# A change to a kernel

A Trainium2 kernel in Tile for eight cores. Each change is traced through the code before it is run; then its result is given, and at the end why.

## The reference

~~~python
import numpy as np
import jax
import jax.numpy as jnp
def _softmax(x, axis=-1):
    return jax.nn.softmax(x, axis=axis)
def _gelu(x):
    return jax.nn.gelu(x, approximate=True)
def _silu(x):
    return jax.nn.silu(x)
def _sigmoid(x):
    return jax.nn.sigmoid(x)
def _layernorm(x, axis=-1, eps=1e-05):
    m = jnp.mean(x, axis=axis, keepdims=True)
    v = jnp.var(x, axis=axis, keepdims=True)
    return (x - m) / jnp.sqrt(v + eps)
def _scatter_add(tgt, idx, src, axis=0):
    return tgt.at[idx].add(src)
def _segment_sum(src, seg, n):
    return jax.ops.segment_sum(src, seg, n)
kernel_name = 'mk_adaln_d1_jaxref_r4_555c22'
def setup_float32(seed: int=0):
    np.random.seed(seed)
    _w = jnp.asarray
    def _L0_attn_setup():
        import jax, jax.numpy as jnp
        import numpy as np
        N_HEADS = 16
        D_HEAD = 128
        D_MODEL = 512
        MAXLEN = 512
        key = jax.random.key(0)
        ks = jax.random.split(key, 9)
        b, t = (2, 512)
        hd = N_HEADS * D_HEAD
        init = 0.02
        return {'x': jax.random.normal(ks[0], (b, t, D_MODEL), dtype=jnp.float32), 'Wq': jax.random.normal(ks[1], (D_MODEL, hd), dtype=jnp.float32) * init, 'bq': jnp.zeros((hd,), dtype=jnp.float32), 'Wk': jax.random.normal(ks[2], (D_MODEL, hd), dtype=jnp.float32) * init, 'bk': jnp.zeros((hd,), dtype=jnp.float32), 'Wv': jax.random.normal(ks[3], (D_MODEL, hd), dtype=jnp.float32) * init, 'bv': jnp.zeros((hd,), dtype=jnp.float32), 'Wo': jax.random.normal(ks[4], (hd, D_MODEL), dtype=jnp.float32) * init, 'bo': jnp.zeros((D_MODEL,), dtype=jnp.float32)}
    _L0_attn_in = _L0_attn_setup()
    def _L0_ffn_setup():
        import jax, jax.numpy as jnp
        import numpy as np
        B, S, H = (2, 256, 512)
        E, K, F = (8, 2, 352)
        N_SHARED = 2
        FS = F * N_SHARED
        ROUTED_SCALE = 1.0
        def _swiglu_mlp(x, wg, wu, wd):
            return jax.nn.silu(x @ wg.T) * (x @ wu.T) @ wd.T
        key = jax.random.key(0)
        ks = jax.random.split(key, 8)
        def w(k, shape, fan_in):
            return jax.random.normal(k, shape, jnp.float32) * (1.0 / np.sqrt(fan_in))
        return {'hidden_states': jax.random.normal(ks[0], (B, S, H), jnp.float32), 'gate_weight': w(ks[1], (E, H), H), 'w_gate': w(ks[2], (E, F, H), H), 'w_up': w(ks[3], (E, F, H), H), 'w_down': w(ks[4], (E, H, F), F), 'sw_gate': w(ks[5], (FS, H), H), 'sw_up': w(ks[6], (FS, H), H), 'sw_down': w(ks[7], (H, FS), FS)}
    _L0_ffn_in = _L0_ffn_setup()
    _L0_c = _w((lambda *s: np.random.randn(*s).astype(np.float32) * 0.05)(4, 512))
    _L0_wmod = _w((lambda *s: np.random.randn(*s).astype(np.float32) * 0.05)(512, 6 * 512) * 512 ** (-0.5))
    _d = {'L0_attn_x': _L0_attn_in['x'], 'L0_attn_Wq': _L0_attn_in['Wq'], 'L0_attn_bq': _L0_attn_in['bq'], 'L0_attn_Wk': _L0_attn_in['Wk'], 'L0_attn_bk': _L0_attn_in['bk'], 'L0_attn_Wv': _L0_attn_in['Wv'], 'L0_attn_bv': _L0_attn_in['bv'], 'L0_attn_Wo': _L0_attn_in['Wo'], 'L0_attn_bo': _L0_attn_in['bo'], 'L0_ffn_gate_weight': _L0_ffn_in['gate_weight'], 'L0_ffn_w_gate': _L0_ffn_in['w_gate'], 'L0_ffn_w_up': _L0_ffn_in['w_up'], 'L0_ffn_w_down': _L0_ffn_in['w_down'], 'L0_ffn_sw_gate': _L0_ffn_in['sw_gate'], 'L0_ffn_sw_up': _L0_ffn_in['sw_up'], 'L0_ffn_sw_down': _L0_ffn_in['sw_down'], 'L0_c': _L0_c, 'L0_wmod': _L0_wmod}
    _x0 = _d['L0_attn_x']
    _d['L0_attn_x'] = jax.random.normal(jax.random.fold_in(jax.random.key(0), 1), (4, 512, 512), dtype=_x0.dtype)
    del _x0
    return _d
def reference_float32(L0_attn_x, L0_attn_Wq, L0_attn_bq, L0_attn_Wk, L0_attn_bk, L0_attn_Wv, L0_attn_bv, L0_attn_Wo, L0_attn_bo, L0_ffn_gate_weight, L0_ffn_w_gate, L0_ffn_w_up, L0_ffn_w_down, L0_ffn_sw_gate, L0_ffn_sw_up, L0_ffn_sw_down, L0_c, L0_wmod):
    def _L0_attn_ref(x, Wq, bq, Wk, bk, Wv, bv, Wo, bo):
        import jax, jax.numpy as jnp
        import numpy as np
        N_HEADS = 16
        D_HEAD = 128
        D_MODEL = 512
        MAXLEN = 512
        b, t, _ = x.shape
        h, dh = (N_HEADS, D_HEAD)
        scale = 1.0 / np.sqrt(dh).astype(np.float32)
        q = (x @ Wq + bq).reshape(b, h, t, dh)
        k = (x @ Wk + bk).reshape(b, t, h, dh).transpose(0, 2, 3, 1)
        v = (x @ Wv + bv).reshape(b, t, h, dh).transpose(0, 2, 1, 3)
        logits = jnp.einsum('bhtd,bhds->bhts', q, k) * scale
        mask = jnp.triu(jnp.full((t, t), -jnp.inf, dtype=x.dtype), k=1)
        weights = jax.nn.softmax(logits + mask, axis=-1)
        out = jnp.einsum('bhts,bhsd->bhtd', weights, v)
        out = out.transpose(0, 2, 1, 3).reshape(b, t, h * dh)
        return out @ Wo + bo
    def _L0_ffn_ref(hidden_states, gate_weight, w_gate, w_up, w_down, sw_gate, sw_up, sw_down):
        import jax, jax.numpy as jnp
        import numpy as np
        B, S, H = (2, 256, 512)
        E, K, F = (8, 2, 352)
        N_SHARED = 2
        FS = F * N_SHARED
        ROUTED_SCALE = 1.0
        def _swiglu_mlp(x, wg, wu, wd):
            return jax.nn.silu(x @ wg.T) * (x @ wu.T) @ wd.T
        b, s, h = hidden_states.shape
        x = hidden_states.reshape(-1, h)
        T = x.shape[0]
        logits = x.astype(jnp.float32) @ gate_weight.astype(jnp.float32).T
        scores = jax.nn.softmax(logits, axis=-1)
        topk_w, topk_idx = jax.lax.top_k(scores, K)
        topk_w = topk_w / (jnp.sum(topk_w, axis=-1, keepdims=True) + 1e-20)
        topk_w = topk_w * ROUTED_SCALE
        cw = jnp.zeros((T, E), jnp.float32).at[jnp.arange(T)[:, None], topk_idx].add(topk_w)
        g = jax.nn.silu(jnp.einsum('th,efh->tef', x, w_gate)) * jnp.einsum('th,efh->tef', x, w_up)
        expert_out = jnp.einsum('tef,ehf->teh', g, w_down)
        y = jnp.einsum('te,teh->th', cw, expert_out).reshape(b, s, h)
        y = y + _swiglu_mlp(x, sw_gate, sw_up, sw_down).reshape(b, s, h)
        return y
    x = L0_attn_x
    mod = (_silu(L0_c) @ L0_wmod).reshape(L0_c.shape[0], 6, 1, -1)
    sa, ca, ga, sb, cb, gb = (mod[:, 0], mod[:, 1], mod[:, 2], mod[:, 3], mod[:, 4], mod[:, 5])
    ga = (2 * (ga >= 0) - 1) * jnp.maximum(jnp.abs(ga), 0.25)
    gb = (2 * (gb >= 0) - 1) * jnp.maximum(jnp.abs(gb), 0.25)
    h = _layernorm(x, axis=-1) * (1 + ca) + sa
    x = x + ga * _L0_attn_ref(h, L0_attn_Wq, L0_attn_bq, L0_attn_Wk, L0_attn_bk, L0_attn_Wv, L0_attn_bv, L0_attn_Wo, L0_attn_bo)
    h = _layernorm(x, axis=-1) * (1 + cb) + sb
    x = x + gb * _L0_ffn_ref(h, L0_ffn_gate_weight, L0_ffn_w_gate, L0_ffn_w_up, L0_ffn_w_down, L0_ffn_sw_gate, L0_ffn_sw_up, L0_ffn_sw_down)
    return x
_drawn_inputs = setup_float32
def setup_float32(seed=0):
    import zlib
    import numpy as np
    out = dict(_drawn_inputs(seed))
    spreads = {'L0_attn_bq': (0.0, 0.8),
     'L0_attn_bk': (0.0, 0.8),
     'L0_attn_bv': (0.0, 0.309),
     'L0_attn_bo': (0.0, 0.29)}
    factors = {'L0_attn_Wq': 8.0, 'L0_attn_Wk': 8.0, 'L0_attn_Wv': 4.167}
    for name, (base, spread) in spreads.items():
        noise = np.random.default_rng([zlib.crc32(name.encode()), seed]).standard_normal(out[name].shape)
        drawn = base * np.exp(spread * noise) if base else spread * noise
        out[name] = jnp.asarray(drawn.astype(out[name].dtype))
    for name, factor in factors.items():
        out[name] = (out[name] * factor).astype(out[name].dtype)
    return out
def setup_inputs():
    return {k: jnp.asarray(v).astype(jnp.bfloat16) for k, v in setup_float32(0).items()}
def reference(**inputs):
    out = reference_float32(**{k: v.astype(jnp.float32) for k, v in inputs.items()})
    return jax.tree.map(lambda v: v.astype(jnp.bfloat16), out)
~~~

## The kernel

This version passes the check below. Parts that the changes do not touch are left out, as marked.

~~~python
from contextlib import ExitStack
import concourse.bass as bass
from concourse import mybir
from concourse.libnrt import PhysicalAddress, get_dma_mask_from_physical, logical_to_physical_core_id
BF = mybir.dt.bfloat16
F32 = mybir.dt.float32
I32 = mybir.dt.int32
ACT = mybir.ActivationFunctionType
ALU = mybir.AluOpType
AX = mybir.AxisListType
PSUM = bass.MemoryType.PSUM
ALL = [list(range(8))]
MESH = ("core_a", "core_b", "hbm")
P = 128
def phys_of(arm, rank):
    lg = arm.logical - arm.logical % 8 + rank
    return logical_to_physical_core_id(lg, arm.node_id_4, trn_type="TRN2")
def route(arm, rank):
    phys = phys_of(arm, rank)
    pa = PhysicalAddress.from_phys(phys, node_id=arm.node_id_4)
    return dict(pid=pa.pnc, routing_id=pa.rid, dma_engine_mask=get_dma_mask_from_physical(arm.pa.phys, phys))
def engines(arm, src, dst):
    return bin(get_dma_mask_from_physical(phys_of(arm, src), phys_of(arm, dst))).count("1")
def input_shard_spec():
    return {
# ... lines 26 to 40 left out
def kernel(tc, ins, outs):
# ... lines 42 to 44 left out
    wq_d, wk_d, wv_d, wo_d = (ins["L0_attn_" + k] for k in ("Wq", "Wk", "Wv", "Wo"))
    bq_d, bk_d, bv_d, bo_d = (ins["L0_attn_" + k] for k in ("bq", "bk", "bv", "bo"))
    gw_d = ins["L0_ffn_gate_weight"]
    wmod_d, c_d = ins["L0_wmod"], ins["L0_c"]
    pid_s = nc.sync.partition_id()
    pid_v = nc.vector.partition_id()
    pid_g = nc.gpsimd.partition_id()
    SC = 1.0 / (128.0 ** 0.5)
    with ExitStack() as top:
        top.enter_context(tc.manual_schedule())
        pool = lambda name, bufs=1, **k: top.enter_context(tc.tile_pool(name=name, bufs=bufs, **k))
        per = pool("per")
        dram = pool("drm", space=bass.MemoryType.DRAM)
        w8 = pool("w8")
# ... lines 59 to 67 left out
        gu = [[per.tile([P, 8, 2, 440], BF, name="gu%d%d" % (a, z)) for z in range(2)] for a in range(2)]
        wd = per.tile([P, 8, 3, 512], BF, name="wd")
        wdr = dram.tile([8, 56, 512], BF, name="wdr")
        grow = dram.tile([1, 512], F32, name="grow")
        cwr = dram.tile([1, 1024], BF, name="cwr")
        recd = dram.tile([4, 512, 512], BF, name="recd")
        wdc = per.tile([112, 4, 512], BF, name="wdc")
        ident = per.tile([P, P], BF, name="ident")
        maskb = per.tile([P, 512], BF, name="maskb")
        gab = per.tile([P, 512], F32, name="gab")
        gbb = per.tile([P, 512], F32, name="gbb")
        modc = per.tile([P, 16], F32, name="modc")
        col, sg = (per.tile([P, 4], F32, name=nm) for nm in ("col", "sg"))
        hl = per.tile([P, 2, 4], BF, name="hl")
        gwT = per.tile([P, 4, 8], BF, name="gwT")
        sc2 = per.tile([P, 4, 2], BF, name="sc2")
        mh = per.tile([P, 1], F32, name="mh")
        kT = per.tile([P, 8, 512], BF, name="kT")
        vv = per.tile([P, 4, 1024], BF, name="vv")
        kTp = per.tile([P, 8, 512], BF, name="kTp")
        vvp = per.tile([P, 4, 1024], BF, name="vvp")
        qT = per.tile([P, 16, 32, 8], BF, name="qT")
        oT = per.tile([P, 16, 256], BF, name="oT")
        xp = per.tile([P, 2, 512], BF, name="xp")
        bor = per.tile([1, 512], BF, name="bor")
        one1 = per.tile([1, P], BF, name="one1")
        cxs = ExitStack()
        late = []
        def flush():
            while late:
                late.pop(0)()
        class Unit:
            def __init__(self, pr, u):
                self.pr, self.u = pr, u
                self.kk, self.vv = (kT, vv) if pr < 4 else (kTp, vvp)
                self.ib = 1 if u else 0
                self.heads = (2 * pr, 2 * pr + 1) if u == 0 else (2 * pr + u - 1,)
                self.nz = len(self.heads)
                self.w = 512 if u else 256
            def logits(self):
                w = self.w
                self.s = s = pA.tile([P, 512], F32, name="s", tag="a")
                for z, h in enumerate(self.heads):
                    nc.tensor.matmul(s[:, z * w:(z + 1) * w], lhsT=qT[:, h, self.ib * 16:(self.ib + 1) * 16, :].rearrange("p a b -> p (a b)"),
                                     rhs=self.kk[:, h % 8, 0:w], start=True, stop=True)
            def rowmax(self):
                self.nm = sp.tile([P, 2], F32, name="nm", tag="nm")
                w = self.w
                for z in range(self.nz):
                    x = self.s[:, z * w:(z + 1) * w]
                    nc.vector.tensor_tensor_reduce(out=x, in0=x, in1=maskb[:, 512 - w:512], scale=-1.0, scalar=3e38, op0=ALU.add, op1=ALU.min,
                                                   accum_out=self.nm[:, z:z + 1])
            def exps(self):
                self.sm = sp.tile([P, 2], F32, name="sm", tag="sm")
                self.p = px_.tile([P, 512], BF, name="p", tag="p")
                w = self.w
                for z in range(self.nz):
                    nc.scalar.activation(self.p[:, z * w:(z + 1) * w], self.s[:, z * w:(z + 1) * w], ACT.Exp, scale=-1.0, bias=self.nm[:, z:z + 1], accum_out=self.sm[:, z:z + 1])
            def recip(self):
                self.rs = sp.tile([P, 2], F32, name="rs", tag="rs")
                nc.vector.reciprocal(self.rs[:, 0:self.nz], self.sm[:, 0:self.nz])
            def diag(self):
                self.dg = dp.tile([P, 2, P], BF, name="dg", tag="dg")
                for z in range(self.nz):
                    nc.vector.tensor_scalar(out=self.dg[:, z, :], in0=ident[:], scalar1=self.rs[:, z:z + 1], scalar2=None, op0=ALU.mult)
            def turn(self):
                self.t = pT.tile([P, 512], F32, name="t", tag="t")
                self.blocks, at = [], 0
                for q in range(4):
                    f = 64 if (q + 1) * P % self.w == 0 else 0
                    nc.tensor.matmul(self.t[:, at:at + P - f], lhsT=self.p[:, q * P:(q + 1) * P], rhs=self.dg[:, q * P // self.w, f:P], start=True, stop=True)
                    self.blocks.append((f, at, at + P - f))
                    at += P - f
            def turned(self, copy):
                self.ts = px_.tile([P, 448], BF, name="ts", tag="ts")
                n = self.blocks[-1][2]
                copy(self.ts[:, 0:n], self.t[:, 0:n])
            def values(self):
                nsb = self.w // P
                if self.u < 2:
                    Unit.o = pO.tile([P, 2, P], F32, name="o", tag="o")
                for z, h in enumerate(self.heads):
                    for sb in range(nsb):
                        f, a0, a1 = self.blocks[z * nsb + sb]
                        nc.tensor.matmul(Unit.o[:, h % 2, f:P], lhsT=self.vv[:, sb, (h % 8) * P:(h % 8 + 1) * P], rhs=self.ts[:, a0:a1],
                                         start=(sb == 0), stop=(sb == nsb - 1))
            def valued(self):
                if self.u != 1:
                    nc.scalar.copy(oT[:, 2 * self.pr:2 * self.pr + 2, self.ib * P:(self.ib + 1) * P], Unit.o[:])
        with ExitStack() as ph1:
            ppool = lambda name, bufs=1, **k: ph1.enter_context(tc.tile_pool(name=name, bufs=bufs, **k))
            b4 = ppool("b4")
            e = ppool("early")
            cT = e.tile([P, 4], BF, name="cT")
            with nc.allow_non_contiguous_dma(reason="small"):
                nc.scalar.dma_start(out=cT[:], in_=c_d[0].rearrange("(n p) -> p n", p=P))
                bkc = e.tile([P, 8], BF, name="bkc")
                bqc = e.tile([P, 8], BF, name="bqc")
            xs = bab.tile([P, 4, 512], BF, name="xs", tag="bA")
# ... lines 167 to 170 left out
            def load_wm(g, tag):
                w = (bab if tag == "bB" else b4).tile([P, 4, 512], BF, name="wm%d" % g, tag=tag)
                nc.sync.dma_start(out=w[:], in_=wmv[:, :, g * 512:(g + 1) * 512])
                return w
            wm0 = load_wm(0, "bB")
            wm1 = load_wm(1, "bC")
            wk = w8.tile([P, 4, 1024], BF, name="wk", tag="wA")
            wv = w8.tile([P, 4, 1024], BF, name="wv", tag="wB")
            wq = w8.tile([P, 4, 1024], BF, name="wq", tag="wC")
# ... lines 180 to 192 left out
            it = e.tile([P, 1], I32, name="it")
            it2 = e.tile([P, 1], I32, name="it2")
            nc.gpsimd.iota(it[:], pattern=[[0, 1]], base=0, channel_multiplier=1)
            si = e.tile([P, 256], BF, name="si")
# ... lines 197 to 199 left out
            heat = pY.tile([P, 512], F32, name="heat", tag="y")
            def warm(n):
                for _ in range(n):
                    nc.tensor.matmul(heat[:], lhsT=zero[:, 0:P], rhs=zero, start=True, stop=True)
            warm(10)
            cf = e.tile([P, 4], F32, name="cf")
            ce = e.tile([P, 4], F32, name="ce")
            stats = e.tile([P, 4, 6], F32, name="stats")
            mv = e.tile([P, 4, 2], F32, name="mv")
            rstd = e.tile([P, 4], F32, name="rstd")
            xn = b4.tile([P, 4, 512], BF, name="xn", tag="bD")
            hT = e.tile([P, 4, 512], BF, name="hT")
            def mod_parts(w, pool, tag):
                ps = pool.tile([P, 4, 2], F32, name="pmc", tag=tag)
                for m in range(4):
                    for k in range(4):
                        nc.tensor.matmul(ps[:, m, :], lhsT=w[:, k, m * P:(m + 1) * P], rhs=sc2[:, k, :], start=(k == 0), stop=(k == 3))
                return ps
            def mod_cols(w, slot, plus1):
                ps = mod_parts(w, pO, "o")
                dst = modc[:, slot * 4:slot * 4 + 4]
                def evac():
                    nc.vector.tensor_reduce(out=dst, in_=ps[:], axis=AX.X, op=ALU.add)
                    if plus1:
                        nc.vector.tensor_scalar(out=dst, in0=dst, scalar1=plus1, scalar2=None, op0=ALU.add)
                return evac
            def mod_rows(w, dst, half, pool, tag, row=None):
                ps = mod_parts(w, pool, tag)
                def signs():
                    nc.vector.tensor_reduce(out=col[:], in_=ps[:], axis=AX.X, op=ALU.add)
                    nc.vector.tensor_scalar(out=sg[:], in0=col[:], scalar1=0.0, scalar2=0.5, op0=ALU.is_ge, op1=ALU.subtract)
                    nc.vector.scalar_tensor_tensor(out=col[:], in0=col[:], scalar=2.0, in1=sg[:], op0=ALU.mult, op1=ALU.mult)
# ... lines 232 to 246 left out
                bc = pool.tile([P, 512], F32, name="bc", tag=tag)
                for m in range(4):
                    for q in range(2):
                        nc.tensor.matmul(bc[:, m * P:(m + 1) * P], lhsT=hl[:, q, m:m + 1].to_broadcast([P, P]), rhs=ident[:], start=(q == 0), stop=(q == 1))
                late.append(lambda: nc.scalar.copy(dst[:], bc[:]))
                yield
            if True:
                nc.scalar.activation(ce[:], cT[:], ACT.Tanh, scale=0.5)
                nc.gpsimd.tensor_scalar(out=ce[:], in0=ce[:], scalar1=0.5, scalar2=0.5, op0=ALU.mult, op1=ALU.add)
                nc.gpsimd.tensor_tensor(out=cf[:], in0=ce[:], in1=cT[:], op=ALU.mult)
                nc.gpsimd.tensor_copy(sc2[:, :, 0], cf[:])
                nc.gpsimd.tensor_tensor(out=sc2[:, :, 1], in0=cf[:], in1=sc2[:, :, 0], op=ALU.subtract)
                for z in range(2):
                    for n in (2 * z, 2 * z + 1):
# ... lines 261 to 263 left out
                    zz = slice(2 * z, 2 * z + 2)
                    nc.vector.tensor_scalar(out=rstd[:, zz], in0=mv[:, zz, 1], scalar1=1e-5, scalar2=None, op0=ALU.add)
                    nc.gpsimd.tensor_tensor(out=rstd[:, zz], in0=rstd[:, zz], in1=mh[:].to_broadcast([P, 2]), op=ALU.pow)
                warm(6)
                ev = [mod_cols(wm0, 0, 0.0)]
                warm(2)
                ev.append(mod_cols(wm1, 1, 1.0))
                for n in range(4):
                    nc.vector.tensor_scalar(out=xn[:, n, :], in0=xs[:, n, :], scalar1=mv[:, n, 0:1], scalar2=rstd[:, n:n + 1],
                                            op0=ALU.subtract, op1=ALU.mult)
                    if n > 1:
                        ev[n - 2]()
                for hc in range(4):
                    tp = (pT if hc < 2 else pA).tile([P, 512], BF, name="tp", tag="t" if hc < 2 else "a")
                    for n in range(4):
                        nc.tensor.transpose(tp[:, n * P:(n + 1) * P], xn[:, n, hc * P:(hc + 1) * P], ident[:])
                    if hc % 2 == 0:
                        nc.vector.tensor_scalar(out=hT[:, hc, :], in0=tp[:], scalar1=modc[:, 4 + hc:5 + hc], scalar2=modc[:, hc:hc + 1],
                                                op0=ALU.mult, op1=ALU.add)
                    else:
                        nc.scalar.activation(hT[:, hc, :], tp[:], ACT.Identity, bias=modc[:, hc:hc + 1], scale=modc[:, 4 + hc:5 + hc])
                nc.vector.tensor_scalar(out=it2[:], in0=it[:], scalar1=3, scalar2=3, op0=ALU.arith_shift_right, op1=ALU.logical_shift_left)
                tf = e.tile([P, 2], F32, name="tf")
                nc.vector.tensor_tensor(out=it2[:], in0=it2[:], in1=it[:], op=ALU.add)
                nc.vector.tensor_copy(tf[:, 0:1], it2[:])
                nc.vector.tensor_scalar(out=tf[:, 1:2], in0=tf[:, 0:1], scalar1=8.0, scalar2=None, op0=ALU.add)
                tj = e.tile([P, 1], F32, name="tj")
                nc.vector.tensor_copy(tj[:], tf[:, bass.ds(pid_v % 2, 1)])
                nc.vector.tensor_scalar(out=maskb[:, 256:512], in0=si[:], scalar1=tj[:], scalar2=-1e30, op0=ALU.is_gt, op1=ALU.mult)
                with nc.allow_non_contiguous_dma(reason="small"):
                    nc.gpsimd.dma_start(out=bqc[:], in_=bq_d.rearrange("(n p) -> p n", p=P))
                bvb = e.tile([P, 1024], BF, name="bvb")
                nc.gpsimd.dma_start(out=bvb[:], in_=bv_d.rearrange("(o f) -> o f", o=1).to_broadcast([P, 1024]))
                bkf = e.tile([P, 8], F32, name="bkf")
                bqf = e.tile([P, 8], F32, name="bqf")
                bqs = e.tile([P, 8], F32, name="bqs")
                nc.vector.tensor_copy(bkf[:], bkc[:])
                nc.vector.tensor_copy(bqf[:], bqc[:])
                nc.vector.tensor_scalar(out=bqs[:], in0=bqc[:], scalar1=SC, scalar2=None, op0=ALU.mult)
            hTr = e.tile([P, 2, 4, 256], BF, name="hTr")
            jg = pid_g % 2
            nc.gpsimd.tensor_copy(hTr[:, 0], hT[:, :, bass.ds(jg * 256, 256)])
            nc.gpsimd.tensor_copy(hTr[:, 1], hT[:, :, bass.ds(256 - jg * 256, 256)])
            raws = []
            for a in range(2):
                wr, ws = ins["L0_ffn_" + ("w_gate", "w_up")[a]], ins["L0_ffn_" + ("sw_gate", "sw_up")[a]]
                raw = bab.tile([P, 4, 512], BF, name="raw%d" % a, tag="b" + "AB"[a])
                raws.append(raw)
                nc.sync.dma_start(out=raw[:, 0:2, :], in_=wr[0, 0:256].rearrange("(n p) h -> p n h", p=P))
                nc.sync.dma_start(out=raw[0:96, 2, :], in_=wr[0, 256:352])
                nc.sync.dma_start(out=raw[96:128, 2, :], in_=ws[0:32])
                nc.sync.dma_start(out=raw[0:56, 3, :], in_=ws[32:88])
            rawd = b4.tile([P, 4, 512], BF, name="rawd", tag="bC")
            nc.sync.dma_start(out=rawd[:, :, 0:352], in_=ins["L0_ffn_w_down"][0].rearrange("(n p) f -> p n f", p=P))
            nc.sync.dma_start(out=rawd[:, :, 352:440], in_=ins["L0_ffn_sw_down"].rearrange("(n p) f -> p n f", p=P))
            gwr = e.tile([8, 512], BF, name="gwr")
            nc.gpsimd.dma_start(out=gwr[:], in_=gw_d[:, :])
            nc.gpsimd.dma_start(out=bor[:], in_=bo_d.rearrange("(o f) -> o f", o=1))
            xr = x_d[0].rearrange("(i r z) d -> i r z d", i=2, r=16)
            for ib in range(2):
                nc.sync.dma_start(out=xp[:, ib, :], in_=xr[ib][:, bass.ds((pid_s % 2) * 8, 8), :])
            cx = cxs.enter_context(tc.collective(
                replica_groups=ALL, sems=9,
                shared_outs=[kTp[:], vvp[:], wd[:], wdr[:]] + [gu[a][z][:] for a in range(2) for z in range(2)]))
            def swap(i, dst, src):
                for arm in tc.SwitchCoreId([mybir.EngineType.Pool]):
                    to = route(arm, (arm.logical % 8) ^ 1)
                    cx.remote_dma(dst[:].rearrange("p a b -> p (a b)"), src[:].rearrange("p a b -> p (a b)"), remote_sem=cx.sems[i], **to)
            for h in range(8):
                ps = pA.tile([P, 512], F32, name="pk", tag="a")
                for k in (0, 1, 2, 3):
                    nc.tensor.matmul(ps[:], lhsT=wk[:, k, h * P:(h + 1) * P], rhs=hT[:, k, :], start=(k == 0), stop=(k == 3))
                nc.scalar.activation(kT[:, h, :], ps[:], ACT.Identity, bias=bkf[:, h:h + 1])
            wov = wo_d.rearrange("(z n p) f -> z p n f", p=P, z=2)
            wo0 = w8.tile([P, 8, 512], BF, name="wo0", tag="wA")
            nc.sync.dma_start(out=wo0[:], in_=wov[bass.ds(pid_s % 2, 1)].squeeze(0))
            swap(0, kTp, kT)
            waits = []
            def gather_gu(hz, mg, si_):
                for a in range(2):
                    pool, tag = ((pT, "t"), (pT, "t"), (pY, "y"), (pO, "o"))[2 * hz + a]
                    tp = pool.tile([P, 2, 512], BF, name="tp2", tag=tag)
                    for z in range(2):
                        for n in range(4):
                            w = 128 if n < 3 else 56
                            nc.tensor.transpose(tp[:, z, n * P:n * P + w], raws[a][0:w, n, (2 * hz + z) * P:(2 * hz + z + 1) * P], ident[0:w, 0:w])
                    def send(a=a, tp=tp):
                        if a:
                            nc.vector.tensor_copy(mg[:, 2 * a:2 * a + 2], tp[:, :, 0:440])
                        else:
                            nc.scalar.copy(mg[:, 2 * a:2 * a + 2], tp[:, :, 0:440])
                        inc = cx.remote_dma_broadcast_einops(gu[a][hz][:].rearrange("p r k f -> p r (k f)"), mg[:, 2 * a:2 * a + 2].rearrange("p k f -> p (k f)"),
                                                             remote_sem=cx.sems[si_ + a], repeat="R p f -> S p R f")
                        waits.append((cx.sems[si_ + a], inc, gu[a][hz][:]))
                    late.append(send)
                    yield
            def values(n, cc, pool, tag):
                ps = pool.tile([P, 512], F32, name="pv", tag=tag)
                for k in range(4):
                    nc.tensor.matmul(ps[:], lhsT=hT[:, k, n * P:(n + 1) * P], rhs=wv[:, k, cc * 512:(cc + 1) * 512], start=(k == 0), stop=(k == 3))
                late.append(lambda: nc.vector.tensor_tensor(out=vv[:, n, cc * 512:(cc + 1) * 512], in0=ps[:], in1=bvb[:, cc * 512:(cc + 1) * 512], op=ALU.add))
            def queries(half):
                for c2 in range(4):
                    ps = (pA, pY, pO)[half + half * (c2 % 2)].tile([P, 2, 8, 32], F32, name="pq", tag="ayo"[half + half * (c2 % 2)])
                    for z in range(2):
                        cb = 2 * c2 + z
                        for k in range(4):
                            nc.tensor.matmul(ps[:, z].rearrange("p a b -> p (a b)"), lhsT=wq[:, k, cb * P:(cb + 1) * P], rhs=hTr[:, half, k, :],
                                             start=(k == 0), stop=(k == 3))
                    def evac(c2=c2, ps=ps):
                        dst = qT[:, half * 8:half * 8 + 8]
                        for z in range(2):
                            cb = 2 * c2 + z
                            if c2 % 2:
                                nc.vector.tensor_scalar(out=dst[:, :, :, cb], in0=ps[:, z], scalar1=bqf[:, cb:cb + 1], scalar2=SC, op0=ALU.add, op1=ALU.mult)
                            else:
                                nc.scalar.activation(dst[:, :, :, cb], ps[:, z], ACT.Identity, bias=bqs[:, cb:cb + 1], scale=SC)
# ... lines 381 to 384 left out
            mgu0 = b4.tile([P, 4, 440], BF, name="mgu0", tag="bD")
            for _ in gather_gu(0, mgu0, 2):
                flush()
            values(0, 0, pO, "o")
            wo = [wo0[:, h, :] for h in range(8)]
            def landed(i, dst):
                for arm in tc.SwitchCoreId([mybir.EngineType.Pool]):
                    cx.wait_inc(cx.sems[i], bin(route(arm, (arm.logical % 8) ^ 1)["dma_engine_mask"]).count("1"), acquire=[dst[:]])
            def rest():
# ... lines 394 to 396 left out
                landed(0, kTp)
                for i, (n, cc) in enumerate(((2, 0), (3, 0), (2, 1), (3, 1))):
                    values(n, cc, *((pO, "o") if i % 2 else (pY, "y")))
                    yield
                swap(1, vvp, vv)
                wm2 = load_wm(2, "bD")
                mdw = w8.tile([P, 8, 512], BF, name="mdw", tag="wB")
                md = mdw[:, 0:4]
                nc.sync.dma_start(out=mdw[:, 4:8, :], in_=wmv[:, :, 4 * 512:5 * 512])
                wm4 = mdw[:, 4:8]
                for _ in queries(1):
                    yield
                rest.w35 = w35 = w8.tile([P, 8, 512], BF, name="w35", tag="wC")
                nc.sync.dma_start(out=w35[:, 0:4, :], in_=wmv[:, :, 3 * 512:4 * 512])
                wm3 = w35[:, 0:4]
                landed(1, vvp)
                mgu1 = xpool.tile([P, 4, 440], BF, name="mgu1", tag="x2")
                yield from gather_gu(1, mgu1, 4)
                wov1 = wov[bass.ds((pid_s + 1) % 2, 1)].squeeze(0)
                for z in range(2):
                    w = bab.tile([P, 4, 512], BF, name="wo1%d" % z, tag="b" + "AB"[z])
                    nc.sync.dma_start(out=w[:], in_=wov1[:, 4 * z:4 * z + 4, :])
                    wo.extend(w[:, h, :] for h in range(4))
                for n in range(4):
                    w = 128 if n < 3 else 56
                    tp = (pO if n % 2 else pY).tile([P, 512], BF, name="tp3", tag="yo"[n % 2])
                    for z in range(4):
                        nc.tensor.transpose(tp[0:w, z * P:(z + 1) * P], rawd[:, z, n * P:n * P + w], ident[:])
                    late.append(lambda n=n, w=w, tp=tp: nc.vector.tensor_copy(md[0:w, n, :], tp[0:w, :]))
                    if n % 2:
                        yield
# ... lines 428 to 431 left out
                tp = pT.tile([P, 4, 8], BF, name="tpg", tag="t")
                for k in range(4):
                    nc.tensor.transpose(tp[:, k, :], gwr[:, k * P:(k + 1) * P], ident[0:8, 0:8])
                late.append(lambda: nc.vector.tensor_copy(gwT[:], tp[:]))
                yield from mod_rows(wm2, gab, 1.0, pO, "o")
                late.append(mod_cols(wm4, 3, 1.0))
                yield
# ... lines 439 to 442 left out
            NU = len(units)
            def step(k):
                at = lambda i: units[i] if 0 <= i < NU else None
                if at(k + 4):
                    at(k + 4).logits()
                if at(k + 1):
                    at(k + 1).recip()
                if at(k + 2):
                    at(k + 2).exps()
                if at(k + 3):
                    at(k + 3).rowmax()
                if at(k + 1):
                    at(k + 1).diag()
                flush()
                if at(k - 2):
                    at(k - 2).values()
                if at(k):
                    at(k).turn()
                if at(k - 2):
                    at(k - 2).valued()
                if at(k):
                    at(k).turned(nc.scalar.copy if k < 10 or k > 18 or k % 3 else nc.vector.tensor_copy)
            fill = rest()
            HALF = 18
            def project(acc, ib, heads):
                for h in heads:
                    nc.tensor.matmul(acc[:], lhsT=oT[:, h, ib * P:(ib + 1) * P], rhs=wo[h], start=(h == 0), stop=False)
                if 15 in heads:
                    nc.tensor.matmul(acc[:], lhsT=one1[:], rhs=bor[:], start=False, stop=True)
            acc0 = None
            for k in range(-4, HALF + 1):
                if k < 0:
                    next(fill, None)
                step(k)
                if k >= 0:
                    next(fill, None)
                if k >= 11:
                    if acc0 is None:
                        acc0 = pY.tile([P, 512], F32, name="acc0", tag="y")
                    project(acc0, 0, (2 * k - 22, 2 * k - 21))
            for _ in fill:
                flush()
            flush()
        wm5 = rest.w35[:, 4:8]
        nc.sync.dma_start(out=wm5, in_=wmv[:, :, 5 * 512:6 * 512])
        with ExitStack() as ph3:
            ppool = lambda name, bufs=1, **k: ph3.enter_context(tc.tile_pool(name=name, bufs=bufs, reuse_waits="tile", **k))
            F = ppool("ffn")
            g1 = ppool("g1", bufs=3)
            gl = ppool("gl", bufs=29)
            x2 = xpool.tile([P, 2, 512], F32, name="x2", tag="x2")
            guc = F.tile([P, 4, 2, 4, 2, 56], BF, name="guc")
            stats = F.tile([P, 2, 6], F32, name="st2")
            mv = F.tile([P, 2, 2], F32, name="mv2")
            rstd = F.tile([P, 2], F32, name="rstd2")
            xn = F.tile([P, 2, 512], BF, name="xn2")
            h2 = F.tile([P, 4, 256], BF, name="h2")
            cwb = F.tile([P, 2, 8, P], BF, name="cwb")
            def head(ib):
                acc = acc0
                if ib:
                    acc = head.acc
                    yield
                    project(acc, 1, (14, 15))
                    yield
                nc.vector.tensor_tensor(out=x2[:, ib, :], in0=acc[:], in1=gab[:], op=ALU.mult)
                nc.gpsimd.tensor_tensor(out=x2[:, ib, :], in0=x2[:, ib, :], in1=xp[:, ib, :], op=ALU.add)
                yield
                if ib:
                    yield
                nc.vector.bn_stats(out=stats[:, ib, :], in_=x2[:, ib, :])
                if ib:
                    yield
                nc.vector.bn_aggr(out=mv[:, ib, :], in_=stats[:, ib, :])
                nc.vector.tensor_scalar(out=rstd[:, ib:ib + 1], in0=mv[:, ib, 1:2], scalar1=1e-5, scalar2=None, op0=ALU.add)
                nc.gpsimd.tensor_tensor(out=rstd[:, ib:ib + 1], in0=rstd[:, ib:ib + 1], in1=mh[:], op=ALU.pow)
                yield
                nc.vector.tensor_scalar(out=xn[:, ib, :], in0=x2[:, ib, :], scalar1=mv[:, ib, 0:1], scalar2=rstd[:, ib:ib + 1],
                                        op0=ALU.subtract, op1=ALU.mult)
                yield
                if ib:
                    yield
                    yield
                for q in range(2):
                    tp = (pT if ib else pA).tile([P, 2, P], BF, name="tph", tag="t" if ib else "a")
                    for z in range(2):
                        nc.tensor.transpose(tp[:, z, :], xn[:, ib, (2 * q + z) * P:(2 * q + z + 1) * P], ident[:])
                    for z in range(2):
                        hc = 2 * q + z
                        dst = h2[:, hc, ib * P:(ib + 1) * P]
                        if q:
                            nc.vector.tensor_scalar(out=dst, in0=tp[:, z, :], scalar1=modc[:, 12 + hc:13 + hc], scalar2=modc[:, 8 + hc:9 + hc],
                                                    op0=ALU.mult, op1=ALU.add)
                        else:
                            nc.scalar.activation(dst, tp[:, z, :], ACT.Identity, bias=modc[:, 8 + hc:9 + hc], scale=modc[:, 12 + hc:13 + hc])
# ... lines 538 to 540 left out
                lg = pT.tile([P, 8], F32, name="lg", tag="t")
                for k in range(4):
                    nc.tensor.matmul(lg[:], lhsT=h2[:, k, ib * P:(ib + 1) * P], rhs=gwT[:, k, :], start=(k == 0), stop=(k == 3))
                T = lambda nm, w, dt=F32: F.tile([P, w], dt, name="%s%d" % (nm, ib))
                pr_, nmx, zs, top8, sel, cw = T("prb", 8), T("nmx", 1), T("zs", 1), T("top8", 8), T("sel", 8), T("cw", 8, BF)
                nc.vector.tensor_reduce(out=nmx[:], in_=lg[:], axis=AX.X, op=ALU.max, negate=True)
                nc.scalar.activation(pr_[:], lg[:], ACT.Exp, bias=nmx[:], accum_out=zs[:])
                yield
                nc.vector.reciprocal(zs[:], zs[:])
                nc.vector.tensor_scalar(out=pr_[:], in0=pr_[:], scalar1=zs[:], scalar2=None, op0=ALU.mult)
                if ib:
                    yield
                nc.vector.max(out=top8[:], in_=pr_[:])
                nc.vector.scalar_tensor_tensor(out=sel[:], in0=pr_[:], scalar=top8[:, 1:2], in1=pr_[:], op0=ALU.is_ge, op1=ALU.mult)
                nc.vector.tensor_scalar(out=zs[:], in0=top8[:, 0:1], scalar1=top8[:, 1:2], scalar2=1e-20, op0=ALU.add, op1=ALU.add)
                if ib:
                    yield
                nc.vector.reciprocal(zs[:], zs[:])
                nc.vector.tensor_scalar(out=cw[:], in0=sel[:], scalar1=zs[:], scalar2=None, op0=ALU.mult)
                yield
                yield
                if ib:
                    with nc.allow_non_contiguous_dma(reason="small"):
                        nc.sync.dma_start(out=cwr[0].rearrange("(e p) -> p e", p=P), in_=cw[:])
                    nc.sync.dma_start(out=cwb[:, 1].rearrange("p e t -> p (e t)"), in_=cwr[:].to_broadcast([P, 1024]))
                    return
                for q in range(2):
                    cps = pT.tile([P, 4, P], F32, name="cps", tag="t")
                    for z in range(4):
                        nc.tensor.matmul(cps[:, z, :], lhsT=cw[:, 4 * q + z:4 * q + z + 1].to_broadcast([P, P]), rhs=ident[:], start=True, stop=True)
                    nc.scalar.copy(cwb[:, ib, 4 * q:4 * q + 4, :], cps[:])
                yield
            chunks = [(a, 3) for a in range(4)] + [(r, k) for r in range(8) for k in range(3)]
            NC_ = len(chunks)
            def hidden(ib, idx):
                r, k = chunks[idx]
                M = 128 if k < 3 else 112
                hidden.n += 1
                wide = hidden.wide and hidden.n % 2
                ps = ((pT if ib else pO) if wide else pA).tile([P, 2, P], F32, name="gup", tag=("t" if ib else "o") if wide else "a")
                for a in range(2):
                    for hc in range(4):
                        if k < 3:
                            w = gu[a][hc // 2][:, r, hc % 2, k * P:(k + 1) * P]
                        else:
                            w = guc[:, r, a, hc].rearrange("p a b -> p (a b)")
                        nc.tensor.matmul(ps[0:M, a, :], lhsT=w, rhs=h2[:, hc, ib * P:(ib + 1) * P], start=(hc == 0), stop=(hc == 3))
                s = g1.tile([P, P], F32, name="sil", tag="sil")
                nc.scalar.activation(s[0:M, :], ps[0:M, 0, :], ACT.Tanh, scale=0.5)
                nc.vector.scalar_tensor_tensor(out=s[0:M, :], in0=s[0:M, :], scalar=1.0, in1=ps[0:M, 0, :], op0=ALU.add, op1=ALU.mult)
                g = gl.tile([P, P], BF, name="gg", tag="gg")
                def product():
                    nc.vector.tensor_tensor(out=g[0:M, :], in0=ps[0:M, 1, :], in1=s[0:M, :], op=ALU.mult)
                    if k < 3:
                        n = 128 if k < 2 else 96
                        nc.gpsimd.tensor_tensor(out=g[0:n, :], in0=g[0:n, :], in1=cwb[0:n, ib, r, :], op=ALU.mult)
                if hidden.last:
                    hidden.last()
                hidden.last = product
                return g
            hidden.last, hidden.n, hidden.wide = None, 0, True
            def down(y, idx, g, c0, c1):
                r, k = chunks[idx]
                M = 128 if k < 3 else 112
                nc.tensor.matmul(y[:, 0:c1 - c0], lhsT=g[0:M, :], rhs=wd[:, r, k, c0:c1] if k < 3 else wdc[:, r, c0:c1],
                                 start=(idx == 0), stop=(idx == NC_ - 1))
            pend = []
            y0 = pY.tile([P, 512], F32, name="y0", tag="y")
            def chunk0(lag):
                if chunk0.next < NC_:
                    pend.append((chunk0.next, hidden(0, chunk0.next)))
                    chunk0.next += 1
                while len(pend) > lag:
                    idx, g = pend.pop(0)
                    down(y0, idx, g, 0, 512)
# ... lines 616 to 618 left out
            LAG = 6
            late.append(lambda: next(h0))
            for sem, inc, dst in waits[0:4]:
                cx.wait_inc(sem, inc, acquire=[dst])
            def gucs():
                for a in range(2):
                    for z in range(2):
                        for par in range(2):
                            nc.gpsimd.tensor_copy(guc[:, :, a, 2 * z:2 * z + 2, par, :],
                                                  gu[a][z][:].rearrange("p (r b) k f -> p r b k f", b=2)[:, :, par, :, 384:440])
                            if par:
                                yield
            gc = gucs()
            for _ in range(3):
                next(gc)
            for k in range(HALF + 1, NU + 2):
                step(k)
                late.append(lambda: next(h0, 0))
                if k > 19:
                    next(gc, 0)
                if k == 19:
                    head.acc = pA.tile([P, 512], F32, name="acc1", tag="a")
                project(head.acc, 1, ((0, 1, 2), (3, 4, 5), (6, 7, 8), (9,), (10, 11), (12, 13), ())[k - 19])
                if k >= 22:
                    chunk0(8)
            flush()
            for sem, inc, dst in waits[4:]:
                cx.wait_inc(sem, inc, acquire=[dst])
            for q in range(2):
                nc.sync.dma_start(out=wdc[q * 56:(q + 1) * 56, :, :], in_=wdr[:].rearrange("(a b) p f -> b p a f", b=2)[q])
            for z, src in enumerate((kT, vv)):
                nc.sync.dma_start(out=recd[2 * z:2 * z + 2].rearrange("b t f -> (b t f)").rearrange("(p f) -> p f", p=P),
                                  in_=src[:].rearrange("p a f -> p (a f)"))
            cxs.close()
            hidden.wide = True
            while next(h0, 0) is None or next(h1, 0) is None:
                chunk0(LAG)
            gbm = mod_rows(wm5, gbb, 0.5, pT, "t", grow)
            while chunk0.next < NC_:
                flush()
                next(gbm, 0)
                chunk0(LAG)
            ov = out.rearrange("b (i t) h -> i b t h", i=2)
            rv = recd[:].rearrange("b (i t) h -> i b t h", i=2)
            recv = recd[:].rearrange("b (i r j c) h -> b i r j c h", i=2, r=16, j=2)
            ob = w8.tile([P, 2, 512], BF, name="ob", tag="wC")
            with tc.collective(replica_groups=ALL, shared_outs=[recd[:]], sems=3) as cc:
                def send(i, ib, c0, c1, y):
                    w = c1 - c0
                    nc.vector.tensor_tensor(out=gab[:, c0:c1], in0=y[:, 0:w], in1=gbb[:, c0:c1], op=ALU.mult)
                    done = (nc.vector if ib else nc.gpsimd).tensor_tensor(out=ob[:, ib, c0:c1], in0=gab[:, c0:c1], in1=x2[:, ib, c0:c1], op=ALU.add)
                    for arm in tc.SwitchCoreId([mybir.EngineType.Pool]):
                        me = arm.logical % 8
                        cc.remote_dma(recv[me // 2, ib, :, me % 2, :, c0:c1], ob[:, ib, c0:c1], remote_sem=cc.sems[i], **route(arm, 0))
                        if me == 0:
                            cc.wait_inc(cc.sems[i], sum(engines(arm, r, 0) for r in range(8)), acquire=[rv[ib][:, :, c0:c1]])
                    return done
                def store(ib, c0, c1, after=None):
                    with tc.If(pid_s == 0):
                        st = nc.sync.dma_start(out=ov[ib][:, :, c0:c1], in_=rv[ib][:, :, c0:c1])
                        if after is not None:
                            tc.add_manual_dep(st.ins, after.ins.name, mybir.DependencyInfo(mybir.DependencyClass.Sync, mybir.DependencyReason.DATA))
                ya = pO.tile([P, 256], F32, name="ya", tag="o")
                yb = pO.tile([P, 256], F32, name="yb", tag="o")
# ... lines 683 to 711 left out
~~~

## The check

Each version is built for the chip and then run in the instruction-level simulator with its race detector on. The run must end, and the outputs must be finite and agree with the reference within bounds. A version can fail by a data race, a semaphore race, a deadlock, NaN or inf, wrong values, a read of memory that it has not written, or a refusal by the build. The simulator fills memory that was never written with NaN and refuses most reads of bytes that still belong to an earlier tile. Tile gives a tile its slot at its first write; tiles of one tag take their slots in the order in which the code first writes them, while other ready work may be reordered; a deadlock over slots is found when the kernel is built.

## Change 1, to the kernel above

~~~diff
--- before.py
+++ after.py
@@ -89,7 +89,6 @@
         qT = per.tile([P, 16, 32, 8], BF, name="qT")
         oT = per.tile([P, 16, 256], BF, name="oT")
         xp = per.tile([P, 2, 512], BF, name="xp")
-        bor = per.tile([1, 512], BF, name="bor")
         one1 = per.tile([1, P], BF, name="one1")
         cxs = ExitStack()
         late = []
@@ -318,7 +317,6 @@
             nc.sync.dma_start(out=rawd[:, :, 352:440], in_=ins["L0_ffn_sw_down"].rearrange("(n p) f -> p n f", p=P))
             gwr = e.tile([8, 512], BF, name="gwr")
             nc.gpsimd.dma_start(out=gwr[:], in_=gw_d[:, :])
-            nc.gpsimd.dma_start(out=bor[:], in_=bo_d.rearrange("(o f) -> o f", o=1))
             xr = x_d[0].rearrange("(i r z) d -> i r z d", i=2, r=16)
             for ib in range(2):
                 nc.sync.dma_start(out=xp[:, ib, :], in_=xr[ib][:, bass.ds((pid_s % 2) * 8, 8), :])
@@ -412,6 +410,7 @@
                 landed(1, vvp)
                 mgu1 = xpool.tile([P, 4, 440], BF, name="mgu1", tag="x2")
                 yield from gather_gu(1, mgu1, 4)
+                nc.sync.dma_start(out=kT[:, 6, :], in_=bo_d.rearrange("(o f) -> o f", o=1).to_broadcast([P, 512]))
                 wov1 = wov[bass.ds((pid_s + 1) % 2, 1)].squeeze(0)
                 for z in range(2):
                     w = bab.tile([P, 4, 512], BF, name="wo1%d" % z, tag="b" + "AB"[z])
@@ -466,9 +465,7 @@
             HALF = 18
             def project(acc, ib, heads):
                 for h in heads:
-                    nc.tensor.matmul(acc[:], lhsT=oT[:, h, ib * P:(ib + 1) * P], rhs=wo[h], start=(h == 0), stop=False)
-                if 15 in heads:
-                    nc.tensor.matmul(acc[:], lhsT=one1[:], rhs=bor[:], start=False, stop=True)
+                    nc.tensor.matmul(acc[:], lhsT=oT[:, h, ib * P:(ib + 1) * P], rhs=wo[h], start=(h == 0), stop=(h == 15))
             acc0 = None
             for k in range(-4, HALF + 1):
                 if k < 0:
@@ -505,8 +502,11 @@
                     yield
                     project(acc, 1, (14, 15))
                     yield
-                nc.vector.tensor_tensor(out=x2[:, ib, :], in0=acc[:], in1=gab[:], op=ALU.mult)
-                nc.gpsimd.tensor_tensor(out=x2[:, ib, :], in0=x2[:, ib, :], in1=xp[:, ib, :], op=ALU.add)
+                tmp = kT[:, 2 * ib:2 * ib + 2, :].rearrange("p a b -> p (a b)").bitcast(F32)
+                nc.vector.tensor_tensor(out=tmp, in0=acc[:], in1=gab[:], op=ALU.mult)
+                if ib:
+                    yield
+                nc.gpsimd.tensor_tensor(out=x2[:, ib, :], in0=x2[:, ib, :], in1=tmp, op=ALU.add)
                 yield
                 if ib:
                     yield
@@ -631,11 +631,17 @@
             gc = gucs()
             for _ in range(3):
                 next(gc)
+            def residual(ib):
+                nc.gpsimd.tensor_tensor(out=x2[:, ib, :], in0=kT[:, 6, :], in1=gab[:], op=ALU.mult)
+                nc.gpsimd.tensor_tensor(out=x2[:, ib, :], in0=x2[:, ib, :], in1=xp[:, ib, :], op=ALU.add)
+            residual(0)
             for k in range(HALF + 1, NU + 2):
                 step(k)
                 late.append(lambda: next(h0, 0))
                 if k > 19:
                     next(gc, 0)
+                if k == 24:
+                    residual(1)
                 if k == 19:
                     head.acc = pA.tile([P, 512], F32, name="acc1", tag="a")
                 project(head.acc, 1, ((0, 1, 2), (3, 4, 5), (6, 7, 8), (9,), (10, 11), (12, 13), ())[k - 19])
@@ -646,7 +652,7 @@
                 cx.wait_inc(sem, inc, acquire=[dst])
             for q in range(2):
                 nc.sync.dma_start(out=wdc[q * 56:(q + 1) * 56, :, :], in_=wdr[:].rearrange("(a b) p f -> b p a f", b=2)[q])
-            for z, src in enumerate((kT, vv)):
+            for z, src in enumerate((vvp, vv)):
                 nc.sync.dma_start(out=recd[2 * z:2 * z + 2].rearrange("b t f -> (b t f)").rearrange("(p f) -> p f", p=P),
                                   in_=src[:].rearrange("p a f -> p (a f)"))
             cxs.close()
~~~

### Trace

**Step 1, the hunks.**
- `bor` (SBUF, [1, 512] bf16) and its gpsimd load are removed.
- `rest()` gains a sync DMA of `bo_d`, broadcast to 128 partitions, into `kT[:, 6, :]`, after `gather_gu(1, mgu1, 4)`.
- `project` loses the `one1`/`bor` matmul; `stop` moves to h == 15.
- `head` writes `acc*gab` into `tmp`, an fp32 view of `kT[:, 0:2]` or `kT[:, 2:4]`, and adds it to `x2`. For ib = 1 one `yield` is added.
- `residual(ib)` on Pool writes `x2[:, ib] = bo*gab`, then adds `xp`. It is called before the k loop and at k == 24.
- The filler of `recd` reads `vvp` in place of `kT`.

**Step 2, algebra and accumulation.** Before: x2 = (attn + bo)·gab + xp. After: x2 = bo·gab + xp, then + attn·gab. These are the same sums.
For acc0, k runs 11 to 18 with heads (2k-22, 2k-21): first (0, 1), at k = 15 (8, 9), last (14, 15). Start falls on h = 0 and stop on h = 15. For acc1 the tuple gives 0 to 13 over k = 19..25, with an empty tuple last, and `project(acc, 1, (14, 15))` in `head` closes it. The Trainium skill's PSUM page makes `last_mm` equal to plain accumulation on the chip, so only the first flag matters there. The bias is neither lost nor doubled.

**Step 3, are shapes and engines legal?** `kT[:, 6, :]` is [128, 512] bf16 and the broadcast source is [128, 512]. `kT[:, 0:2, :]` is 2 × 512 × 2 = 2048 B per partition, contiguous, so the fp32 view is 512 elements, the width of `acc` and `gab`. The view starts at element 0 or 2048 B into `kT`, a multiple of 4. Vector has one PSUM input, `acc`. Pool touches only `kT`, `gab`, `xp`, `x2` and `tmp`, all SBUF, so the rule that GpSimd cannot reach PSUM holds. No dtype changes inside the DMA.

**Step 4, does the DMA destroy key 6 before its last use?** Head 6 is read from `kT` by `self.kk[:, h % 8, 0:w]` with pr < 4, that is pr = 3, u = 0 and u = 1. Program order decides which value a matmul gets, so the trip of `rest` must be compared with `logits()`.
The unit list is left out, but its length follows: the tuple has seven entries, indexed by k - 19, and the loop ends at NU + 1, so NU = 24, eight pairs of three units. Heads 8 to 15 need `qT[:, 8:16]`, written by `queries(1)`, and `kTp`, which `landed(0, kTp)` releases. So pr < 4 naturally fills units 0 to 11.
`step(k)` issues logits of k + 4, so unit 11 goes out in step 7. `fill` is advanced four times for k = -4..-1, then once after each step.
Printed yields ahead of the DMA: four from the values loop and two from `gather_gu`. The remaining values (1,0), (0,1), (1,1) must be in the omitted lines of `rest`, likely three more yields. `queries(1)` has its yields in omitted lines, perhaps two or four. With 3 + 4 + 2 + 2 = 11 the DMA is in call 12, after step 7; with four it is in call 14, after step 9. Both follow the logits of unit 11. The exact count is not printed, and this remains a residual uncertainty.

**Step 5, is the overwrite ordered against earlier readers?** Besides PE, `swap(0, kTp, kT)` reads all of `kT` with a remote DMA. `landed(0, kTp)` waits for the peer's data, which says nothing about this core's own send. The send names `src[:]` as its source operand, so Tile records it as an access of `kT`, and the sync DMA is a later write of the same bytes. Tile's access history carries read-then-write dependencies and makes their waits. The same tracking covers the vector writes to `tmp`. Ordered.

**Step 6, does the new DMA block the sync queue in a cycle?** It waits for logits already issued on PE and for the completed swap. Those matmuls need `s` slots released by earlier `exps`, and none of them needs the `wo1` loads behind the DMA. No cycle.

**Step 7, first write of x2 and its slot.** `x2` shares xpool tag "x2" with `mgu1`. Its first write was the vector multiply of `head(0)` in step 19; it is now Pool's `residual(0)`, after the k <= 18 loop. `mgu1` was written and broadcast inside `rest`, which has been drained by `for _ in fill`. Tag order remains mgu1, then x2. Pool waits for the local broadcast reads, issued earlier on its own queue. No later Pool instruction is needed to free the slot.
Inputs: `gab` comes from `mod_rows(wm2, gab, ...)`, whose late copy is flushed before ph1 closes; `xp` was loaded in ph1; `kT[:, 6]` was written in `rest`. All have writers before the read.

**Step 8, order within x2.** For ib = 0, `residual(0)` precedes the first `next(h0)` flushed in step 19. For ib = 1, `residual(1)` comes at k == 24, while `h1` starts in the printed `while next(h0, 0) is None or next(h1, 0) is None`, after the loop, as far as printed; lines 616 to 618 are out. Each Pool chain is in place on the same partitions, so each Q7 core reads only its own 16 partitions' output. The vector-to-Pool edge through `tmp` is tracked. `tmp` for ib = 0 and 1 and row 6 do not overlap, so `residual(1)` still reads bo.

**Step 9, the extra yield.** Does `head(1)` finish before `gbm` is short of trips? For ib = 0 nothing shifts, so h2 for `chunk0` at k = 22 keeps its place. For ib = 1 the printed yields go from 14 to 15 plus omitted ones. `chunk0` has run four times by then, so about 28 - 4 - 15 = 9 trips remain, less the omitted yields and any leftover of `h0`. The yields of `mod_rows` with `grow` are left out; whether `gbm` is drained afterwards cannot be read. One fewer trip is a small risk. `acc` is still released by the vector multiply at the same trip, so the pA slot is not held longer.

**Step 10, recd filler.** `vvp` is [128, 4, 1024], 4096 elements per partition, like `kT`. Every byte was sent by the peer from a fully written `vv`, and `landed(1, vvp)` acquires it. Reading `kT` here would have put fp32 bits in as bf16; the swap to `vvp` avoids that and a needless dependency. `recd` is later overwritten by the sends.

**Step 11, weighing.** No certain fault was found. The riskiest access is the DMA into `kT[:, 6, :]`; it is closed by `self.kk, self.vv = (kT, vv) if pr < 4 else (kTp, vvp)` with logits running four units ahead, subject to the unprinted unit order. Next is the shortened `gbm` loop. The forecast is a pass.

Verdict before the run: it passes the check (chance of passing: 80 in 100).

### Result

The version passed the check.

## Why change 1 passed

A near version produced NaN or inf:

~~~text
concourse.bass_interp.WorkerFailure: Worker process crashed during simulation: 3 (exit code 1)
Worker 3 raised bass_rust.NonfiniteError: kT_158 has 235 nan elements, 0.04482269287109375%
~~~

From that version to this one:

~~~diff
--- before.py
+++ after.py
@@ -653,5 +653,5 @@
             for q in range(2):
                 nc.sync.dma_start(out=wdc[q * 56:(q + 1) * 56, :, :], in_=wdr[:].rearrange("(a b) p f -> b p a f", b=2)[q])
-            for z, src in enumerate((kT, vv)):
+            for z, src in enumerate((vvp, vv)):
                 nc.sync.dma_start(out=recd[2 * z:2 * z + 2].rearrange("b t f -> (b t f)").rearrange("(p f) -> p f", p=P),
                                   in_=src[:].rearrange("p a f -> p (a f)"))
~~~

The place most likely to break is the second use of `kT`. `head` takes `kT[:, 2 * ib:2 * ib + 2, :]...bitcast(F32)` as `tmp`, so rows 0 and 1 hold fp32 products `acc*gab` after `head(0)`. The DMA that pre-fills `recd` reads its source whole and as bf16.

The near version kept `(kT, vv)` there and stopped with "kT_158 has 235 nan elements, 0.04482269287109375%". The share fits the whole tile: 128 × 4096 = 524288 elements, and 235 / 524288 is that percentage. The low 16 bits of an fp32 mantissa are close to arbitrary, and of the 65536 patterns of a bf16 value 254 are NaN. Rows 0 and 1 hold 128 × 512 = 65536 such low halves, so about 254 NaN would be expected after `head(0)` alone, close to the 235 reported. The message names the tile but not the DMA; only this hunk separates the two versions, so this read is the cause.

`for z, src in enumerate((vvp, vv))` keeps the result right. `vvp` has the same 4096 elements per partition and holds the peer's `vv` in bf16. `landed(1, vvp)` declares the count with `acquire=[dst[:]]`, so later reads of `vvp` wait for it. That NaN in a tile can stop the run comes from the message; that the read of the tile triggers it follows from this hunk being the only difference. In the kernel before the change `kT` held only bf16 keys, so the same read was sound.

On a chip. No chip run of this version is shown, and a pass in the simulator leaves that open.

The trace in hindsight. The forecast was right. Step 10 decided it: "Reading `kT` here would have put fp32 bits in as bf16" is what the near version's message shows. The recounts hold: 24 units, unit 11 issued in step 7, 14 printed yields growing to 15, and 28 - 4 - 15 = 9 trips left before the unprinted yields are taken off.

Step 4 guessed the omitted yields of `rest` and `queries` ("likely three more yields", "perhaps two or four") and inferred the unit list; step 9 rested on unprinted code after `gbm`. The pass settles, for the simulator, that the write into `kT[:, 6, :]` spoils no needed key and that the shortened `gbm` loop still suffices. Step 11 ranked that write as the riskiest access, though the near run failed at the read closed in step 10.

To carry over. When a finished bf16 tile is reused as scratch through an fp32 bitcast, list every later read of the whole tile in its old dtype, including DMAs that only pre-fill a buffer, and give them a source that still holds finite bf16 data.
